# A change to a kernel

A Trainium2 kernel in Tile for eight cores. Each change is traced through the code before it is run; then its result is given, and at the end why.

## The inputs

From the reference program:

~~~python
kernel_name = 'mk_seq_preln_d1_jaxref_r4_57722a'
~~~

The reference program's inputs, by name, type and shape, before any split over the cores:

~~~text
L0_attn_y_all: bfloat16 [2, 2048, 256]
L0_attn_Wq: bfloat16 [256, 256]
L0_attn_bq: bfloat16 [256]
L0_attn_Wk: bfloat16 [256, 256]
L0_attn_bk: bfloat16 [256]
L0_attn_Wv: bfloat16 [256, 256]
L0_attn_bv: bfloat16 [256]
L0_attn_Wo: bfloat16 [256, 256]
L0_attn_bo: bfloat16 [256]
L0_ffn_W_r: bfloat16 [256, 256]
L0_ffn_W_k: bfloat16 [256, 256]
L0_ffn_W_v: bfloat16 [256, 256]
L0_ffn_mu_r: bfloat16 [256]
L0_ffn_mu_k: bfloat16 [256]
~~~

## The kernel

This version passes the check below.

~~~python
import contextlib
import concourse.bass as bass
import concourse.tile as tile
from concourse import mybir
from concourse.libnrt import PhysicalAddress, get_dma_mask_from_physical, logical_to_physical_core_id
from concourse.masks import make_identity
F32 = mybir.dt.float32
BF16 = mybir.dt.bfloat16
ALU = mybir.AluOpType
ACTF = mybir.ActivationFunctionType
AX = mybir.AxisListType
POOL = mybir.EngineType.Pool
T = 2048
D = 256
EPS = 1e-5
NEG = -1e30
SHIFT = 16.0
ROW_LO = 1e-29
ROW_HI = 1e36
GROUP = [list(range(8))]
def input_shard_spec():
    return {}
def rank_phys(arm, r):
    lg = arm.logical - arm.logical % 8 + r
    phys = logical_to_physical_core_id(lg % 128, arm.node_id_4, trn_type="TRN2")
    return PhysicalAddress.from_phys(phys), get_dma_mask_from_physical(arm.pa.phys, phys)
def kernel(tc, ins, outs):
    nc = tc.nc
    x = ins["L0_attn_y_all"]
    out = outs[0]
    pid = nc.partition_id()
    c = pid % 4
    with contextlib.ExitStack() as ctx:
        const = ctx.enter_context(tc.sbuf_pool(name="const", bufs=1))
        work = ctx.enter_context(tc.sbuf_pool(name="work", bufs=4))
        psS = ctx.enter_context(tc.psum_pool(name="psS", bufs=3))
        psA = ctx.enter_context(tc.psum_pool(name="psA", bufs=3))
        psC = ctx.enter_context(tc.psum_pool(name="psC", bufs=2))
        def wtile(n, shape=(128, 2, D), dt=BF16):
            return const.tile(list(shape), dt, name=n)
        edges = wtile("edges", (128, 128))
        x1r = wtile("x1r", (32, D), F32)
        fin = [wtile(f"fin{s}", (128, 8, D)) for s in range(4)]
        flags = wtile("flags", (128, 8), F32)
        nc.vector.memset(flags[:], 1.0)
        nc.vector.memset(edges[:], 0.0)
        nc.vector.memset(x1r[:], 0.0)
        cc = ctx.enter_context(
            tc.collective(replica_groups=GROUP, shared_outs=[t[:] for t in fin + [edges, x1r, flags]], sems=8)
        )
        ET = mybir.EngineType
        ctx.enter_context(tc.manual_schedule(engines={ET.PE, ET.Activation, ET.DVE, ET.Pool, ET.SP}))
        x_sb = wtile("x_sb", (128, 4, 4, D))
        xv = x[:, :, :].rearrange("b (s u p) d -> p s b u d", p=128, u=4)
        w = {}
        def load_x(t, eng, s=slice(0, 4)):
            eng.dma_start(out=x_sb[:, s, t, :], in_=xv[:, s, bass.ds(pid // 4, 1), bass.ds((c + t) % 4, 1), :].rearrange("p s b u d -> p s (b u d)"))
        def load_w(n, eng):
            w[n] = wtile(n)
            eng.dma_start(out=w[n][:], in_=ins["L0_" + n][:, :].rearrange("(h p) d -> p h d", p=128))
        vecs = wtile("vecs", (1, 5, D))
        def load_vec(i, n, eng):
            eng.dma_start(out=vecs[:, i, :], in_=ins["L0_" + n][:].rearrange("(o d) -> o d", o=1))
        load_w("attn_Wq", nc.scalar)
        load_w("attn_Wk", nc.scalar)
        load_vec(0, "attn_bq", nc.scalar)
        load_x(0, nc.sync, slice(0, 2))
        load_x(0, nc.sync, slice(2, 4))
        for t in range(1, 4):
            load_x(t, nc.sync)
        for n in ["attn_Wv", "attn_Wo", "ffn_W_r", "ffn_W_k", "ffn_W_v"]:
            load_w(n, nc.sync)
        nc.scalar.preload_act_table_set("exp_and_others")
        ones = wtile("ones", (128, 512))
        nc.vector.memset(ones[:], 1.0)
        ident = wtile("ident", (128, 128))
        make_identity(nc, ident[:])
        for i, n in enumerate(["attn_bv", "attn_bo", "ffn_mu_r", "ffn_mu_k"]):
            load_vec(1 + i, n, nc.gpsimd)
        sht = wtile("sht", (128, 1), F32)
        nc.vector.memset(sht[:], -SHIFT)
        nhalf = wtile("nhalf", (128, 4), F32)
        nc.vector.memset(nhalf[:], -0.5)
        yT = wtile("yT", (128, 2, 4, 129))
        step = wtile("step", (128, 7 * 128))
        nc.vector.memset(step[:, 0:512], 0.0)
        nc.vector.memset(step[:, 512:], 1.0)
        far = wtile("far", (128, 4, 128))
        nc.vector.tensor_copy(far[:].rearrange("p t i -> p (t i)"), step[:, bass.ds(c * 128, 512)])
        edge = wtile("edge", (128, 20))
        nc.vector.memset(edge[:, 8:10], 0.0)
        edge2 = edge[:].rearrange("p (e k) -> p e k", e=2)[:, :, 0:8]
        nc.vector.memset(yT[:, :, :, 0], 0.0)
        onesf = wtile("onesf", (128, 1), F32)
        nc.vector.memset(onesf[:], 1.0)
        warm = psC.tile([128, 512], F32, tag="c", name="warm")
        def spin(n):
            for i in range(n):
                nc.tensor.matmul(warm[:], lhsT=ones[:, 0:128], rhs=ones[:], start=True, stop=True)
        cp_act, cp_dve = nc.scalar.copy, nc.vector.tensor_copy
        def transposed(dst, src, eng):
            pt = psA.tile([128, 2, D], BF16, tag="a", name="wt")
            for h in range(2):
                for g in range(2):
                    nc.tensor.transpose(pt[:, g, h * 128:(h + 1) * 128], src[:, h, g * 128:(g + 1) * 128], ident[:])
            return lambda: eng(dst[:], pt[:])
        xn = wtile("xn", (128, 4, 4, D))
        xnT = wtile("xnT", (128, 2, 4, 4, 128))
        ln = {}
        def bns(g, tiles):
            ln.setdefault(g, [[], wtile("mv" + g, (128, 3 if g[0] == "k" else 2, 2), F32), []])
            for s, t in tiles:
                st = work.tile([128, 6], F32, tag="st", name="st", bufs=8)
                nc.vector.bn_stats(st[:], x_sb[:, s, t, :])
                ln[g][0].append((s, t))
                ln[g][2].append(st)
        def aggr(g):
            for i, st in enumerate(ln[g].pop()):
                nc.vector.bn_aggr(ln[g][1][:, i, :], st[:])
        def stats(g, tiles):
            bns(g, tiles)
            aggr(g)
        def rstd(g):
            tiles, mv = ln[g]
            n = len(tiles)
            rs = wtile("rs" + g, (128, n), F32)
            nc.vector.tensor_scalar(rs[:], mv[:, :, 1], EPS, 1.0, op0=ALU.add, op1=ALU.mult)
            nc.gpsimd.tensor_tensor(rs[:], rs[:], nhalf[:, 0:n], op=ALU.pow)
            ln[g].append(rs)
        def norm(g):
            tiles, mv, rs = ln[g]
            for i, (s, t) in enumerate(tiles):
                nc.vector.tensor_scalar(xn[:, s, t, :], x_sb[:, s, t, :], mv[:, i, 0:1], rs[:, i:i + 1],
                                        op0=ALU.subtract, op1=ALU.mult)
        def turn(g, dst, eng):
            tiles = ln[g][0]
            pt = psA.tile([128, 2, len(tiles), 128], BF16, tag="a", name="xt")
            for i, (s, t) in enumerate(tiles):
                for h in range(2):
                    nc.tensor.transpose(pt[:, h, i, :], xn[:, s, t, h * 128:(h + 1) * 128], ident[:])
            eng(dst, pt[:])
        def keystats(j):
            stats(f"k{j}", [(j, t) for t in (1, 2, 3)])
        def keyturn(j, eng):
            turn(f"k{j}", xnT[:, :, j, 1:4, :], eng)
        wqT, wkT, wvT = wtile("wqT"), wtile("wkT"), wtile("wvT")
        wqk, wvo = wtile("wqk"), wtile("wvo")
        colv, mu1 = wtile("colv", (128, 8), F32), wtile("mu1", (128, 4), F32)
        bqc = wtile("bqc", (128, 2))
        tq = wtile("tq", (128, 2), F32)
        def columns(p, i):
            for h in range(2):
                nc.tensor.matmul(p[:, h:h + 1], lhsT=vecs[:, i, h * 128:(h + 1) * 128], rhs=ones[0:1, 0:1], start=True, stop=True)
        def prep_q():
            p = psA.tile([128, 2, D], F32, tag="a", name="pqk")
            for m in range(2):
                for k in range(2):
                    nc.tensor.matmul(p[:, m, :], lhsT=wqT[:, k, m * 128:(m + 1) * 128], rhs=wkT[:, k, :],
                                     start=(k == 0), stop=(k == 1))
            nc.scalar.activation(wqk[:], p[:], ACTF.Copy, scale=1.0 / 16)
        def prep_tq(pv):
            for m in range(2):
                for k in range(2):
                    nc.tensor.matmul(pv[:, 2 + m:3 + m], lhsT=wkT[:, k, m * 128:(m + 1) * 128], rhs=bqc[:, k:k + 1],
                                     start=(k == 0), stop=(k == 1))
            nc.scalar.activation(tq[:], pv[:, 2:4], ACTF.Copy, scale=1.0 / 16)
        def prep_vo():
            p = psA.tile([128, 2, D], F32, tag="a", name="pvo")
            for m in range(2):
                for k in range(2):
                    nc.tensor.matmul(p[:, m, :], lhsT=wvT[:, k, m * 128:(m + 1) * 128], rhs=w["attn_Wo"][:, k, :],
                                     start=(k == 0), stop=(k == 1))
            nc.scalar.copy(wvo[:], p[:])
        xb = wtile("xb", (128, 4, D), F32)
        bvo = wtile("bvo", (128, D), F32)
        bvr = wtile("bvr", (128, 2, 128))
        def prep_cols():
            pv = psA.tile([128, 8], F32, tag="a", name="pv")
            for i in range(4):
                columns(pv[:, 2 * i:2 * i + 2], i + 1)
            nc.vector.tensor_copy(colv[:], pv[:])
            nc.vector.tensor_scalar(mu1[:], colv[:, 4:8], -1.0, 1.0, op0=ALU.mult, op1=ALU.add)
            for k in range(2):
                nc.gpsimd.tensor_scalar(bvr[:, k, :], ones[:, 0:128], colv[:, k:k + 1], 1.0, op0=ALU.mult, op1=ALU.mult)
        def prep_bias():
            p = psA.tile([128, D], F32, tag="a", name="pbv")
            for k in range(2):
                nc.tensor.matmul(p[:], lhsT=bvr[:, k, :], rhs=w["attn_Wo"][:, k, :], start=(k == 0), stop=False)
            nc.tensor.matmul(p[:], lhsT=ones[0:1, 0:128], rhs=vecs[:, 2, :], start=False, stop=True)
            nc.scalar.copy(bvo[:], p[:])
        def residual(*slots):
            for s in slots:
                nc.gpsimd.tensor_tensor(xb[:, s, :], x_sb[:, s, 0, :], bvo[:], op=ALU.add)
        wr1, wr2, wk1, wk2, wv2 = (wtile(n) for n in ("wr1", "wr2", "wk1", "wk2", "wv2"))
        wrT = wtile("wrT")
        def prep_mu_pool(o):
            for h in range(2):
                nc.gpsimd.tensor_scalar(wr1[:, h, :], wrT[:, h, :], colv[:, 4 + o + h:5 + o + h], 1.0, op0=ALU.mult, op1=ALU.mult)
                nc.gpsimd.tensor_scalar(wr2[:, h, :], wrT[:, h, :], mu1[:, o + h:o + h + 1], 1.0, op0=ALU.mult, op1=ALU.mult)
        def prep_mu(n, d1, d2, o):
            pt = psA.tile([128, 2, D], BF16, tag="a", name="wt")
            for h in range(2):
                for g in range(2):
                    nc.tensor.transpose(pt[:, g, h * 128:(h + 1) * 128], w[n][:, h, g * 128:(g + 1) * 128], ident[:])
            for h in range(2):
                nc.scalar.activation(d1[:, h, :], pt[:, h, :], ACTF.Copy, scale=colv[:, 4 + o + h:5 + o + h])
                nc.scalar.activation(d2[:, h, :], pt[:, h, :], ACTF.Copy, scale=mu1[:, o + h:o + h + 1])
        aT = wtile("aT", (128, 2, 512))
        x1 = wtile("x1", (128, 4, D), F32)
        def queries(i):
            cols = slice(256 * i, 256 * i + 256)
            for m in range(2):
                if 2 * i + m < 3:
                    p = psS.tile([128, 256], F32, tag="s", name="pa")
                else:
                    p = psA.tile([128, 256], F32, tag="a", name="pa")
                for h in range(2):
                    nc.tensor.matmul(p[:], lhsT=wqk[:, h, m * 128:(m + 1) * 128], rhs=xnT[:, h, 2 * i:2 * i + 2, 0, :],
                                     start=(h == 0), stop=(h == 1))
                if m:
                    nc.vector.tensor_scalar(aT[:, m, cols], p[:], tq[:, m:m + 1], 0.0, op0=ALU.add, op1=ALU.add)
                else:
                    nc.scalar.activation(aT[:, m, cols], p[:], ACTF.Identity, bias=tq[:, m:m + 1])
        pT = [wtile(f"pT{j}", (128, 4, (4 - j) * 128)) for j in range(4)]
        def scores(j, t0, per):
            n = (4 - j) * 128
            ps = psS.tile([128, per, n], F32, tag="s", name="ps")
            for i in range(per):
                t = t0 + i
                for h in range(2):
                    nc.tensor.matmul(ps[:, i, :], lhsT=xnT[:, h, j, t, :], rhs=aT[:, h, j * 128:512],
                                     start=(i == 0 and h == 0), stop=(i == per - 1 and h == 1))
            nc.scalar.activation(pT[j][:, t0:t0 + per, :], ps[:], ACTF.Exp, bias=sht[:])
        def near(j):
            p = pT[j][:, 0, 0:128]
            nc.gpsimd.affine_select(out=p, in_=p, compare_op=ALU.is_ge, fill=0.0,
                                    base=0, pattern=[[1, 128]], channel_multiplier=-1)
        def mask(j):
            p = pT[j][:, 1:4, 0:128]
            nc.vector.tensor_tensor(p, p, far[:, 1:4, :], op=ALU.mult)
        pcs = {}
        def context(s, j0, j1, ts=(0, 1, 2, 3)):
            if s not in pcs:
                pcs[s] = [psC.tile([128, 257], F32, tag="c", name="pc"), 0]
            pc, k = pcs[s]
            for j in range(j0, j1):
                for t in ts:
                    pt = pT[j][:, t, (s - j) * 128:(s - j + 1) * 128]
                    for h in range(2):
                        nc.tensor.matmul(pc[:, h * 128:(h + 1) * 128], lhsT=xn[:, j, t, h * 128:(h + 1) * 128], rhs=pt,
                                         start=(k == 0 and h == 0), stop=False)
                    k += 1
                    nc.tensor.matmul(pc[:, 256:257], lhsT=pt, rhs=ones[:, 0:1], start=False, stop=(k == 4 * s + 4))
            pcs[s][1] = k
        po, ys = {}, {}
        l4 = wtile("l4", (128, 4), F32)
        def send(moves):
            for arm in tc.SwitchCoreId([POOL], n=256):
                r = arm.logical % 8
                for move in moves:
                    dst, src, sem, others = move
                    pa, m = rank_phys(arm, 0)
                    if r == 0:
                        cc.wait_entry_barrier(synchronizes=[others])
                        cc.wait_inc(sem, 3 * 16 + 4 * 8, acquire=[others])
                    else:
                        cc.remote_dma(dst(r), src(r) if callable(src) else src, remote_sem=sem, pid=pa.pnc, routing_id=pa.rid, dma_engine_mask=m)
        def send_flag():
            ok = work.tile([128, 4], F32, tag="ok", name="ok", bufs=1)
            nc.vector.tensor_scalar(ok[:], l4[:], ROW_LO, 1.0, op0=ALU.is_ge, op1=ALU.mult)
            nc.vector.scalar_tensor_tensor(ok[:], l4[:], ROW_HI, ok[:], op0=ALU.is_le, op1=ALU.mult)
            nc.vector.tensor_reduce(flags[:, 0:1], ok[:], axis=AX.X, op=ALU.min)
        def post_a(s):
            pc = pcs[s][0]
            cT = work.tile([128, 2, 128], BF16, tag="cT", name="cT")
            nc.scalar.copy(cT[:], pc[:, 0:256].rearrange("p (h i) -> p h i", h=2))
            rl = work.tile([128, 1], F32, tag="rl", name="rl")
            nc.scalar.copy(l4[:, s:s + 1], pc[:, 256:257])
            nc.vector.reciprocal(rl[:], l4[:, s:s + 1])
            po[s] = cT, rl
        def post_b(s):
            cT, rl = po[s]
            p = psA.tile([128, D], F32, tag="a", name="po")
            for h in range(2):
                nc.tensor.matmul(p[:], lhsT=cT[:, h, :], rhs=wvo[:, h, :], start=(h == 0), stop=(h == 1))
            nc.vector.scalar_tensor_tensor(x1[:, s, :], p[:], rl[:], xb[:, s, :], op0=ALU.mult, op1=ALU.add)
            st = work.tile([128, 6], F32, tag="st1", name="st1")
            nc.vector.bn_stats(st[:], x1[:, s, :])
            mv = work.tile([128, 2], F32, tag="mv1", name="mv1")
            nc.vector.bn_aggr(mv[:], st[:])
            rs = work.tile([128, 1], F32, tag="rs1", name="rs1")
            nc.vector.tensor_scalar(rs[:], mv[:, 1:2], EPS, 1.0, op0=ALU.add, op1=ALU.mult)
            nc.gpsimd.tensor_tensor(rs[:], rs[:], nhalf[:, 0:1], op=ALU.pow)
            ys[s] = mv, rs
        def post_y(s):
            mv, rs = ys[s]
            y = work.tile([128, D], BF16, tag="y", name="y")
            nc.vector.tensor_scalar(y[:], x1[:, s, :], mv[:, 0:1], rs[:], op0=ALU.subtract, op1=ALU.mult)
            ys[s] = y
        def post_c(s):
            pt = psA.tile([128, 2, 128], BF16, tag="a", name="yt")
            for h in range(2):
                nc.tensor.transpose(pt[:, h, :], ys[s][:, h * 128:(h + 1) * 128], ident[:])
            nc.scalar.copy(edge2[:, :, 2 * s:2 * s + 2], pt[:, :, 0:128:127].rearrange("p h e -> p e h"))
            if s == 3:
                nc.gpsimd.tensor_copy(edges[:, 0:8], edge[:, 0:8])
                nc.gpsimd.tensor_copy(edges[:, 80:88], edge[:, 10:18])
            nc.scalar.copy(yT[:, :, s, 1:129], pt[:])
        ff, ths = {}, {}
        ev = edges[:].rearrange("p (e n h) -> p e n h", e=2, h=2)
        def cur(s, part, h):
            if s == "row":
                return ev[:, part, :, h]
            return yT[:, h, s, 1 - part:129 - part]
        row = wtile("row", (32, D))
        def ff_k(s, part):
            n = 32 if s == "row" else 128
            if part == 0:
                ff[s] = psA.tile([128, 2, n], F32, tag="a", name="pk")
            p, wt = ff[s], (wk1, wk2)[part]
            for f in range(2):
                for h in range(2):
                    nc.tensor.matmul(p[:, f, :], lhsT=wt[:, h, f * 128:(f + 1) * 128], rhs=cur(s, part, h),
                                     start=(part == 0 and f == 0 and h == 0), stop=(part == 1 and f == 1 and h == 1))
        def ff_relu(s):
            n = 32 if s == "row" else 128
            rk = work.tile([128, 2, n], BF16, tag=f"rk{n}", name="rk")
            nc.scalar.activation(rk[:], ff[s][:], ACTF.Relu)
            ff[s] = rk
        def ff_sq(s, eng=None):
            n = 32 if s == "row" else 128
            rk = ff[s]
            ka = work.tile([128, 2, n], BF16, tag=f"ka{n}", name="ka")
            (eng or nc.vector).tensor_tensor(ka[:], rk[:], rk[:], op=ALU.mult)
            ff[s] = ka
        def ff_r(s, part):
            n = 32 if s == "row" else 128
            if part == 0:
                ths[s] = psS.tile([n, D], F32, tag="s", name="pr_")
            p, wt = ths[s], (wr1, wr2)[part]
            for h in range(2):
                nc.tensor.matmul(p[:], lhsT=cur(s, part, h), rhs=wt[:, h, :],
                                 start=(part == 0 and h == 0), stop=(part == 1 and h == 1))
        def ff_t(s):
            n = 32 if s == "row" else 128
            th = work.tile([n, D], F32, tag=f"th{n}", name="th")
            nc.scalar.activation(th[:], ths[s][:], ACTF.Tanh, scale=0.5)
            ths[s] = th
        def ff_v(s):
            n = 32 if s == "row" else 128
            p = psC.tile([n, D], F32, tag="c", name="pv_")
            for f in range(2):
                nc.tensor.matmul(p[:], lhsT=ff[s][:, f, :], rhs=wv2[:, f, :], start=(f == 0), stop=(f == 1))
            ff[s] = p
        def ff_o(s):
            n = 32 if s == "row" else 128
            o = work.tile([n, D], F32, tag=f"o{n}", name="o")
            nc.vector.scalar_tensor_tensor(o[:], ths[s][:], 1.0, ff[s][:], op0=ALU.add, op1=ALU.mult)
            ff[s] = o
        def ff_x(s):
            o = ff[s]
            if s == "row":
                nc.vector.tensor_tensor(row[:], o[:], x1r[:], op=ALU.add)
            else:
                nc.vector.tensor_tensor(fin[s][:, 0, :], o[:], x1[:, s, :], op=ALU.add)
        ot = out[:, :, :].rearrange("b (s c p) e -> s p b c e", s=4, c=4)
        def fin_move(s):
            f = fin[s]
            return lambda r: f[:, r, :], f[:, 0, :], cc.sems[s], f[:, 1:, :]
        flag_move = (lambda r: flags[:, r:r + 1], flags[:, 0:1], cc.sems[5], flags[:, 1:])
        first_move = (lambda r: edges[:, 16 * (r % 4) + r // 4 * 8:16 * (r % 4) + r // 4 * 8 + 8],
                      lambda r: edge[:, 0:8], cc.sems[4], edges[:])
        last_move = (lambda r: edges[:, 64 + 16 * ((r + 1) % 4) + r // 4 * 8:72 + 16 * ((r + 1) % 4) + r // 4 * 8],
                     lambda r: edge[:, 10:18] if r % 4 < 3 else edge[:, 8:16], cc.sems[7], edges[:])
        x1r_move = (lambda r: x1r[r % 4 * 8 + r // 4 * 4:r % 4 * 8 + r // 4 * 4 + 4, :], x1r[0:4, :], cc.sems[6], x1r[:])
        def store_own(s):
            nc.sync.dma_start(out=ot[s][1:, 0, 0, :], in_=fin[s][1:, 0, :], cond=(pid == 0))
        def store(s, own=0):
            f, ov = fin[s], ot[s]
            nc.sync.dma_start(out=ov[1:, 0, own:, :], in_=f[1:, own:4, :], cond=(pid == 0))
            nc.sync.dma_start(out=ov[1:, 1, :, :], in_=f[1:, 4:8, :], cond=(pid == 0))
        def store_row():
            nc.sync.dma_start(out=out[:, :, :].rearrange("b (s c p) e -> p c (b s) e", s=4, c=4)[0], in_=row[:], cond=(pid == 0))
        def safe_path():
            mask = wtile("mask", (128, 896))
            nc.gpsimd.memset(mask[:], 0.0)
            nc.gpsimd.affine_select(out=mask[:, 384:], in_=mask[:, 384:], compare_op=ALU.is_ge, fill=NEG,
                                    base=0, pattern=[[-1, 512]], channel_multiplier=1)
            xs = x_sb[:].rearrange("p s t d -> p (s t) d")
            ns = xn[:].rearrange("p s t d -> p (s t) d")
            nT = xnT[:].rearrange("p h s t i -> p h (s t i)")
            xt = wtile("xt_s", (128, D), F32)
            yTs = wtile("yTs", (128, 2, 129))
            sp = [0]
            def ps(shape, dt=F32):
                sp[0] += 1
                pool, tag = ((psA, "a"), (psS, "s"))[sp[0] % 2]
                return pool.tile(shape, dt, tag=tag, name="pss")
            def normed(dst, src):
                st = work.tile([128, 6], F32, tag="st1", name="st")
                mv = work.tile([128, 2], F32, tag="mv1", name="mv")
                nc.vector.bn_stats(st[:], src)
                nc.vector.bn_aggr(mv[:], st[:])
                rs = work.tile([128, 1], F32, tag="rs1", name="rs")
                nc.vector.tensor_scalar(rs[:], mv[:, 1:2], EPS, 1.0, op0=ALU.add, op1=ALU.mult)
                nc.gpsimd.tensor_tensor(rs[:], rs[:], nhalf[:, 0:1], op=ALU.pow)
                nc.vector.tensor_scalar(dst, src, mv[:, 0:1], rs[:], op0=ALU.subtract, op1=ALU.mult)
            def flipped(dst, src):
                pt = ps([128, 2, 128], BF16)
                for h in range(2):
                    nc.tensor.transpose(pt[:, h, :], src[:, h * 128:(h + 1) * 128], ident[:])
                nc.scalar.copy(dst, pt[:])
            for b in range(2):
                nc.gpsimd.dma_start(out=xs, in_=x[b].rearrange("(t p) d -> p t d", p=128))
                for t in range(16):
                    normed(ns[:, t, :], xs[:, t, :])
                    flipped(nT[:, :, t * 128:(t + 1) * 128], ns[:, t, :])
                nc.vector.memset(yTs[:, :, 0:1], 0.0)
                for q in range(16):
                    n = q // 4 + 1
                    p = ps([128, 2, 128])
                    for m in range(2):
                        for h in range(2):
                            nc.tensor.matmul(p[:, m, :], lhsT=wqk[:, h, m * 128:(m + 1) * 128], rhs=nT[:, h, q * 128:(q + 1) * 128],
                                             start=(h == 0), stop=(h == 1))
                    a = work.tile([128, 2, 128], BF16, tag="aTs", name="a")
                    for m in range(2):
                        nc.scalar.activation(a[:, m, :], p[:, m, :], ACTF.Identity, bias=tq[:, m:m + 1])
                    mx = work.tile([128, 4], F32, tag="mxs", name="mx")
                    nm = work.tile([128, 1], F32, tag="nms", name="nm")
                    ls = work.tile([128, 4], F32, tag="lss", name="ls")
                    rl = work.tile([128, 1], F32, tag="rl", name="rl")
                    pr = work.tile([128, 4, 512], BF16, tag="prs", name="pr", bufs=1)
                    def score(j):
                        p = ps([128, 512])
                        for h in range(2):
                            nc.tensor.matmul(p[:], lhsT=a[:, h, :], rhs=nT[:, h, j * 512:(j + 1) * 512],
                                             start=(h == 0), stop=(h == 1 and j < n - 1))
                        if j == n - 1:
                            o = 384 - 128 * (q % 4)
                            nc.tensor.matmul(p[:], lhsT=ident[:], rhs=mask[:, o:o + 512], start=False, stop=True)
                        return p
                    for j in range(n):
                        nc.vector.tensor_reduce(mx[:, j:j + 1], score(j)[:], axis=AX.X, op=ALU.max)
                    nc.vector.tensor_reduce(nm[:], mx[:, 0:n], axis=AX.X, op=ALU.max, negate=True)
                    for j in range(n):
                        nc.scalar.activation(pr[:, j, :], score(j)[:], ACTF.Exp, bias=nm[:], accum_out=ls[:, j:j + 1])
                    nc.vector.tensor_reduce(rl[:], ls[:, 0:n], axis=AX.X, op=ALU.add)
                    nc.vector.reciprocal(rl[:], rl[:])
                    prT = work.tile([128, 16, 128], BF16, tag="prTs", name="prT", bufs=1)
                    for j in range(n):
                        pt = ps([128, 4, 128], BF16)
                        for t in range(4):
                            nc.tensor.transpose(pt[:, t, :], pr[:, j, t * 128:(t + 1) * 128], ident[:])
                        nc.vector.tensor_copy(prT[:, 4 * j:4 * j + 4, :], pt[:])
                    cT = work.tile([128, 2, 128], BF16, tag="cT", name="cT")
                    for h in range(2):
                        p = ps([128, 128])
                        for t in range(q + 1):
                            nc.tensor.matmul(p[:], lhsT=ns[:, t, h * 128:(h + 1) * 128], rhs=prT[:, t, :],
                                             start=(t == 0), stop=(t == q))
                        nc.scalar.copy(cT[:, h, :], p[:])
                    p = ps([128, D])
                    for h in range(2):
                        nc.tensor.matmul(p[:], lhsT=cT[:, h, :], rhs=wvo[:, h, :], start=(h == 0), stop=(h == 1))
                    nc.vector.tensor_tensor(xt[:], xs[:, q, :], bvo[:], op=ALU.add)
                    nc.vector.scalar_tensor_tensor(xt[:], p[:], rl[:], xt[:], op0=ALU.mult, op1=ALU.add)
                    y = work.tile([128, D], BF16, tag="y", name="y")
                    normed(y[:], xt[:])
                    flipped(yTs[:, :, 1:129], y)
                    p = ps([128, 2, 128])
                    for f in range(2):
                        for i, wt in enumerate((wk1, wk2)):
                            for h in range(2):
                                nc.tensor.matmul(p[:, f, :], lhsT=wt[:, h, f * 128:(f + 1) * 128], rhs=yTs[:, h, 1 - i:129 - i],
                                                 start=(i == 0 and h == 0), stop=(i == 1 and h == 1))
                    rk = work.tile([128, 2, 128], BF16, tag="rk", name="rk")
                    nc.scalar.activation(rk[:], p[:], ACTF.Relu)
                    ka = work.tile([128, 2, 128], BF16, tag="ka", name="ka")
                    nc.vector.tensor_tensor(ka[:], rk[:], rk[:], op=ALU.mult)
                    p = ps([128, D])
                    for i, wt in enumerate((wr1, wr2)):
                        for h in range(2):
                            nc.tensor.matmul(p[:], lhsT=yTs[:, h, 1 - i:129 - i], rhs=wt[:, h, :],
                                             start=(i == 0 and h == 0), stop=(i == 1 and h == 1))
                    th = work.tile([128, D], F32, tag="th", name="th")
                    nc.scalar.activation(th[:], p[:], ACTF.Tanh, scale=0.5)
                    p = ps([128, D])
                    for f in range(2):
                        nc.tensor.matmul(p[:], lhsT=ka[:, f, :], rhs=wv2[:, f, :], start=(f == 0), stop=(f == 1))
                    o = work.tile([128, D], F32, tag="o", name="o")
                    nc.vector.scalar_tensor_tensor(o[:], th[:], 1.0, p[:], op0=ALU.add, op1=ALU.mult)
                    ob = work.tile([128, D], BF16, tag="y", name="ob")
                    nc.vector.tensor_tensor(ob[:], o[:], xt[:], op=ALU.add)
                    nc.gpsimd.dma_start(out=out[b, q * 128:(q + 1) * 128, :], in_=ob[:])
                    nc.vector.tensor_copy(yTs[:, :, 0:1], yTs[:, :, 128:129])
        spin(4)
        transposed(wqT, w["attn_Wq"], cp_act)()
        transposed(wkT, w["attn_Wk"], cp_act)()
        pvq = psA.tile([128, 4], F32, tag="a", name="pvq")
        columns(pvq, 0)
        nc.scalar.copy(bqc[:], pvq[:, 0:2])
        spin(2)
        stats("oa", [(0, 0), (1, 0)])
        rstd("oa")
        stats("ob", [(2, 0), (3, 0)])
        rstd("ob")
        prep_q()
        prep_tq(pvq)
        spin(1)
        norm("oa")
        turn("oa", xnT[:, :, 0:2, 0, :], cp_act)
        norm("ob")
        turn("ob", xnT[:, :, 2:4, 0, :], cp_act)
        keystats(0)
        rstd("k0")
        queries(0)
        queries(1)
        scores(0, 0, 1)
        norm("k0")
        scores(1, 0, 1)
        keystats(1)
        rstd("k1")
        keyturn(0, cp_act)
        scores(2, 0, 1)
        prep_cols()
        scores(3, 0, 1)
        out_wv = transposed(wvT, w["attn_Wv"], cp_act)
        bns("k2", [(2, 1), (2, 2)])
        norm("k1")
        bns("k2", [(2, 3)])
        aggr("k2")
        rstd("k2")
        scores(0, 1, 1)
        scores(0, 2, 1)
        out_wv()
        keyturn(1, cp_act)
        scores(0, 3, 1)
        near(0)
        near(1)
        keystats(3)
        rstd("k3")
        mask(0)
        norm("k2")
        prep_vo()
        scores(1, 1, 1)
        scores(1, 2, 1)
        context(0, 0, 1)
        post_a(0)
        keyturn(2, cp_dve)
        scores(1, 3, 1)
        prep_bias()
        residual(0)
        near(2)
        near(3)
        mask(1)
        norm("k3")
        scores(2, 1, 2)
        context(1, 0, 1)
        post_b(0)
        scores(2, 3, 1)
        context(1, 1, 2)
        residual(1)
        residual(2)
        residual(3)
        post_a(1)
        keyturn(3, cp_act)
        mask(2)
        post_y(0)
        context(2, 0, 2)
        post_b(1)
        scores(3, 1, 3)
        transposed(wrT, w["ffn_W_r"], cp_act)()
        post_c(0)
        mask(3)
        out_wv2 = transposed(wv2, w["ffn_W_v"], lambda o, i: nc.scalar.activation(o, i, ACTF.Copy, scale=0.5))
        post_y(1)
        prep_mu_pool(0)
        context(2, 2, 3)
        post_a(2)
        out_wv2()
        context(3, 0, 1)
        post_c(1)
        post_b(2)
        prep_mu("ffn_W_k", wk1, wk2, 2)
        context(3, 1, 3)
        post_y(2)
        context(3, 3, 4)
        post_a(3)
        ff_k(0, 0)
        ff_k(0, 1)
        ff_relu(0)
        post_c(2)
        ff_sq(0, nc.gpsimd)
        post_b(3)
        ff_r(0, 0)
        ff_r(0, 1)
        ff_t(0)
        ff_k(1, 0)
        ff_k(1, 1)
        ff_v(0)
        ff_relu(1)
        ff_o(0)
        ff_x(0)
        store_own(0)
        nc.sync.dma_start(out=x1r[0:4, :], in_=x1[0:1, :, :])
        ff_r(1, 0)
        ff_r(1, 1)
        ff_t(1)
        ff_k(2, 0)
        ff_k(2, 1)
        post_y(3)
        post_c(3)
        ff_relu(2)
        ff_sq(1)
        send_flag()
        send([fin_move(0), first_move, last_move, x1r_move, flag_move])
        store(0, 1)
        ff_v(1)
        ff_r(2, 0)
        ff_r(2, 1)
        ff_k(3, 0)
        ff_k(3, 1)
        ff_o(1)
        ff_sq(2)
        ff_x(1)
        ff_relu(3)
        ff_t(2)
        ff_v(2)
        ff_r(3, 0)
        ff_r(3, 1)
        ff_t(3)
        ff_sq(3)
        ff_v(3)
        ff_o(2)
        ff_x(2)
        ff_o(3)
        ff_x(3)
        good = psA.tile([1, 8], F32, tag="a", name="good")
        nc.tensor.matmul(good[:], lhsT=onesf[:], rhs=flags[:], start=True, stop=True)
        least = wtile("least", (1, 1), F32)
        bad = wtile("bad", (1, 1), mybir.dt.int32)
        ff_k("row", 0)
        ff_r("row", 0)
        ff_k("row", 1)
        ff_relu("row")
        ff_sq("row")
        ff_r("row", 1)
        ff_t("row")
        ff_v("row")
        nc.vector.tensor_reduce(least[:], good[:], axis=AX.X, op=ALU.min)
        nc.vector.tensor_scalar(bad[:], least[:], 127.5, 1.0, op0=ALU.is_lt, op1=ALU.mult)
        ff_o("row")
        ff_x("row")
        send([fin_move(1), fin_move(2), fin_move(3)])
        store_own(1)
        store(1, 1)
        store(2)
        store(3)
        store_row()
        redo = nc.values_load(bad[0:1, 0:1], min_val=0, max_val=1)
        with tc.If(redo > 0):
            safe_path()
~~~

## The check

Each version is built for the chip and then run in the instruction-level simulator with its race detector on. The run must end, and the outputs must be finite and agree with the reference within bounds. A version can fail by a data race, a semaphore race, a deadlock, NaN or inf, wrong values, a read of memory that it has not written, or a refusal by the build. The simulator fills memory that was never written with NaN and refuses most reads of bytes that still belong to an earlier tile. Tile gives a tile its slot at its first write; tiles of one tag take their slots in the order in which the code first writes them, while other ready work may be reordered; a deadlock over slots is found when the kernel is built.

## Change 1, to the kernel above

~~~diff
--- before.py
+++ after.py
@@ -43,8 +43,8 @@
         fin = [wtile(f"fin{s}", (128, 8, D)) for s in range(4)]
         flags = wtile("flags", (128, 8), F32)
         nc.vector.memset(flags[:], 1.0)
-        nc.vector.memset(edges[:], 0.0)
-        nc.vector.memset(x1r[:], 0.0)
+        nc.gpsimd.memset(edges[:], 0.0)
+        nc.gpsimd.memset(x1r[:], 0.0)
         cc = ctx.enter_context(
             tc.collective(replica_groups=GROUP, shared_outs=[t[:] for t in fin + [edges, x1r, flags]], sems=8)
         )
@@ -302,9 +302,6 @@
             for h in range(2):
                 nc.tensor.transpose(pt[:, h, :], ys[s][:, h * 128:(h + 1) * 128], ident[:])
             nc.scalar.copy(edge2[:, :, 2 * s:2 * s + 2], pt[:, :, 0:128:127].rearrange("p h e -> p e h"))
-            if s == 3:
-                nc.gpsimd.tensor_copy(edges[:, 0:8], edge[:, 0:8])
-                nc.gpsimd.tensor_copy(edges[:, 80:88], edge[:, 10:18])
             nc.scalar.copy(yT[:, :, s, 1:129], pt[:])
         ff, ths = {}, {}
         ev = edges[:].rearrange("p (e n h) -> p e n h", e=2, h=2)
@@ -602,8 +599,8 @@
         ff_relu(1)
         ff_o(0)
         ff_x(0)
+        nc.sync.dma_start(out=x1r[0:4, :], in_=x1[0:1, :, :])
         store_own(0)
-        nc.sync.dma_start(out=x1r[0:4, :], in_=x1[0:1, :, :])
         ff_r(1, 0)
         ff_r(1, 1)
         ff_t(1)
@@ -612,9 +609,11 @@
         post_y(3)
         post_c(3)
         ff_relu(2)
+        nc.scalar.copy(edges[:, 0:8], edge[:, 0:8])
+        nc.scalar.copy(edges[:, 80:88], edge[:, 10:18])
         ff_sq(1)
         send_flag()
-        send([fin_move(0), first_move, last_move, x1r_move, flag_move])
+        send([fin_move(0), first_move, last_move, flag_move])
         store(0, 1)
         ff_v(1)
         ff_r(2, 0)
@@ -636,6 +635,7 @@
         ff_x(2)
         ff_o(3)
         ff_x(3)
+        send([x1r_move, fin_move(1), fin_move(2), fin_move(3)])
         good = psA.tile([1, 8], F32, tag="a", name="good")
         nc.tensor.matmul(good[:], lhsT=onesf[:], rhs=flags[:], start=True, stop=True)
         least = wtile("least", (1, 1), F32)
@@ -652,7 +652,6 @@
         nc.vector.tensor_scalar(bad[:], least[:], 127.5, 1.0, op0=ALU.is_lt, op1=ALU.mult)
         ff_o("row")
         ff_x("row")
-        send([fin_move(1), fin_move(2), fin_move(3)])
         store_own(1)
         store(1, 1)
         store(2)
~~~

### Trace

1. Hunks in order.
   - Hunk 1: the `edges` (128x128 BF16) and `x1r` (32x256 F32) memsets move from VectorE to GpSimd, still before `tc.collective`.
   - Hunk 2: `post_c` loses the two Pool copies into `edges[:, 0:8]` and `edges[:, 80:88]`.
   - Hunk 3: the SP DMA into `x1r[0:4, :]` is issued before `store_own(0)`.
   - Hunk 4: two ScalarE copies fill the same `edges` columns after `ff_relu(2)`, and `x1r_move` (sem 6) leaves the first send.
   - Hunk 5: a second send of `x1r_move` and fin moves 1 to 3 (sems 6, 1, 2, 3) is placed after `ff_x(3)`.
   - Hunk 6: the old second send after `ff_x("row")` goes.

2. Memsets. Are the operands legal on Pool? Both tiles are in SBUF, start at partition 0 and hold at most 128 partitions. The Trainium skill's GPSIMD page lists memset among that engine's operations and forbids only PSUM.
   Who needs the zeros finished? Remote writers of core 0's `edges` and `x1r` must land after them. Both tiles are in `shared_outs=[t[:] for t in fin + [edges, x1r, flags]]`, given to `tc.collective` after the memsets in the code. That entry tracks the tiles, whichever engine wrote them, and the memset of `flags` still comes from VectorE. The entry's body is not printed. What the code shows is that the tiles are named to it after their writes, and that receivers call `wait_entry_barrier`. `manual_schedule` begins later, so these memsets are ordinary traced instructions. No missing order appears.

3. Local edge copies. Sources: `edge` has 20 columns, and `edge2` views it as e=2, k=10, columns 0:8 of each half. `post_c(s)` writes columns 2s, 2s+1 and 10+2s, 11+2s by ScalarE: s=0 gives 0,1 and 10,11; s=3 gives 6,7 and 16,17. After `post_c(3)`, 0:8 and 10:18 are complete. The new copies come after `post_c(3)` and `ff_relu(2)`, so all eight source pairs are written first. Writer and reader are both on ScalarE, where Tile still has to order the read after the write; it tracks RAW through tile access, so the order exists. Shapes are 128x8 to 128x8, BF16 in SBUF, legal for ScalarE. Copy is in every table set, so the exp set stays usable.

4. Do those copies reach their readers? Core 0 reads `edges` in `ff_k("row", 0)` through `ev[:, 0, :, h]` and in part 1 through `ev[:, 1, :, h]`. Core 0's own columns are 16*0+0 = 0:8 and 64+16*1+0 = 80:88, exactly the two copies. The PE reads need the ScalarE copies and the Pool acquire of `edges[:]`. Both are earlier in program order and both touch the same tile, so Tile waits on both. The removed Pool copies had Pool order ahead of the send; now the acquire, which covers all of `edges`, takes a cross-engine wait on ScalarE instead. Does ScalarE in turn wait on that send? The copies precede `send([fin_move(0), first_move, ...])`, so no wait runs the other way.

5. Do the copies overlap remote bytes? First-move destinations: r=1 16:24, r=4 8:16, r=7 56:64. Last-move: r=1 96:104, r=3 64:72, r=4 88:96, r=7 72:80. None meets 0:8 or 80:88. On the other cores the local copies fill their own `edges`, which no remote move targets, since `rank_phys(arm, 0)` sends everything to core 0. For r%4=3 the source is `edge[:, 8:16]`: columns 8:10 are memset and 10:16 written by `post_c`. No two accesses collide.

6. SP reorder. The DMA `x1r[0:4, :] <- x1[0:1, :, :]` needs x1 slots 0 to 3. `post_b(3)` writes slot 3 long before, ahead of `ff_r(0, 0)`. `store_own(0)` reads `fin[0][1:, 0, :]`, written by `ff_x(0)`. The two share no bytes, and SP waits only on earlier VectorE work, so the swap closes.

7. `x1r_move` later. The lines are `x1r[r % 4 * 8 + r // 4 * 4 : +4]` and source `x1r[0:4, :]`. Destinations: r=1 rows 8:12, r=4 rows 4:8, r=7 rows 28:32. Core 0's local DMA fills rows 0:4, disjoint. Does the sender's remote DMA read rows 0:4 before the local DMA lands? The local DMA is traced first, and Tile adds the completion wait; issue order alone would not do, since the DMA page requires the completion semaphore. The wait comes from the tracked RAW on `x1r`.
   Does the reader still come after the acquire? `ff_x("row")` reads `x1r[:]` in `nc.vector.tensor_tensor(row[:], o[:], x1r[:], ...)`, and it stands after the new send. The old place of the remaining moves was after `ff_x("row")`; leaving `x1r_move` there would have failed, but the send was lifted above it. That question is settled by the printed order.

8. Semaphores. First send: 0, 4, 7, 5. Second: 6, 1, 2, 3. Each is used in one move, each wait is `3 * 16 + 4 * 8` = 80, fed by seven senders once each. No index is shared between sends, so no foreign increment can satisfy a wait. Every arm walks the list in the same order.

9. Can the earlier second send stall? On core 0, Pool waits for 6, 1, 2, 3. Senders need `x1r` and `fin[1..3][:, 0, :]`, made by `ff_x(1)`, `ff_x(2)`, `ff_x(3)`, all before the send. Their Pool queue holds the first send, which on r≠0 only issues DMAs and needs `fin[0]`, `edge` and `flags[:, 0:1]`, all produced earlier. Nothing a sender does needs core 0 past the entry barrier.
   On core 0, the following PE, ScalarE and VectorE row work has no Pool instruction in it: `ff_sq("row")` defaults to VectorE. `ff_x("row")` waits for the Pool block, which waits for `ff_x(3)`, which is earlier on VectorE. No cycle forms. The block is on `[POOL]` only, so `good` and the row matmuls need just the first send's acquires.

10. Stores and pool slots. `store(1, 1)`, `store(2)` and `store(3)` still follow the send that acquires `fin[s][:, 1:, :]`; `store(0, 1)` follows the first. `store_row` follows `ff_x("row")`. No pool tile is added, removed or reordered: the order of tags a, s and c is unchanged, so no slot wait changes. `fin[s][:, 0, :]` is written only before its move is sent. The `safe_path` branch is untouched and its condition `bad` still derives from acquired `flags`.

11. Weighing. No certain or possible fault was found. The riskiest new access is the ScalarE write of `edges[:, 0:8]` and `edges[:, 80:88]` between the collective's entry and Pool's acquire; it closes on the program order before `first_move` with `edges[:]` acquired, and on the disjoint column arithmetic. The late `x1r_move` closes on its place above `ff_x("row")`. What remains open is only the unseen collective entry after Pool memsets. The forecast is a pass.

Verdict before the run: it passes the check (chance of passing: 85 in 100).

### Result

The version passed the check.

## Why change 1 passed

A near version failed with a data race:

~~~text
concourse.bass_interp.WorkerRaceCondition: Worker process crashed during simulation: 1 (exit code 1)
Worker 1 raised bass_rust.RaceCondition: Multi-core race on x1r_117: prior op issued by core 3, current op issued by core 0 (detected on core 0)
READ(x1r_117) without proper synchronization with prior op WRITE(x1r_117) that updates collective_6_88 to 16, but this READ only waited on collective_6_88 >= 0.
[cut]
~~~

From that version to this one:

~~~diff
--- before.py
+++ after.py
@@ -636,4 +636,5 @@
         ff_o(3)
         ff_x(3)
+        send([x1r_move, fin_move(1), fin_move(2), fin_move(3)])
         good = psA.tile([1, 8], F32, tag="a", name="good")
         nc.tensor.matmul(good[:], lhsT=onesf[:], rhs=flags[:], start=True, stop=True)
@@ -652,5 +653,4 @@
         ff_o("row")
         ff_x("row")
-        send([x1r_move, fin_move(1), fin_move(2), fin_move(3)])
         store_own(1)
         store(1, 1)
~~~

The easiest place to break was the read of `x1r[:]` in `ff_x("row")`: `nc.vector.tensor_tensor(row[:], o[:], x1r[:], op=ALU.add)`. Seven peers write rows 4:32 of core 0's `x1r` remotely. The change takes `x1r_move` out of the first send, so its protection moves with it.

By the settled rule, `cc.wait_inc(sem, 3 * 16 + 4 * 8, acquire=[others])` executes nothing itself. It makes later accesses of the acquired buffer, not earlier ones, wait for the count, here 80 on sem 6. The position of `send` relative to the read therefore decides the case.

In this version `send([x1r_move, fin_move(1), fin_move(2), fin_move(3)])` stands after `ff_x(3)` and above `ff_x("row")`, so the read waits for 80. The near version had the same call below `ff_x("row")`. Its message names the pair: core 3's WRITE of `x1r_117`, which takes `collective_6_88` to 16, and core 0's READ, which "only waited on collective_6_88 >= 0". The read came before the declaration and got no wait.

Rows 0:4 are filled locally by the SP DMA, and no remote destination meets them. The ScalarE copies into `edges` precede `first_move`, and their columns 0:8 and 80:88 meet no remote destination. The run is a simulator pass; the chip is not run.

The trace in hindsight. Step 7 decided it: it said leaving `x1r_move` below `ff_x("row")` "would have failed", and the near run confirms that.

Step 4 is false in "the acquire ... takes a cross-engine wait on ScalarE": `wait_inc` executes nothing; later accesses of `edges` wait.

Step 6 is false in "SP waits only on earlier VectorE work": the DMA into `x1r[0:4, :]` also overwrites bytes of the memset, now on GpSimd.

Step 9 is false in "Pool waits for 6, 1, 2, 3" and "`ff_x("row")` waits for the Pool block": the read of `x1r` waits for sem 6 to reach 80, and Pool is not held by the counts.

Step 2 rested on the unseen collective entry; the pass settles that doubt for the simulator.

To carry over. When a remote move is shifted to another send, check that its `wait_inc` with the buffer in `acquire=` still stands above every local read that takes the peers' data from that buffer, because later accesses of it wait for the count and earlier ones do not.
